# A change to a kernel

A Trainium2 kernel in Tile for eight cores. Each change is traced through the code before it is run; then its result is given, and at the end why.

## The reference

~~~python
import numpy as np
import jax
import jax.numpy as jnp
def _softmax(x, axis=-1):
    return jax.nn.softmax(x, axis=axis)
def _gelu(x):
    return jax.nn.gelu(x, approximate=True)
def _silu(x):
    return jax.nn.silu(x)
def _sigmoid(x):
    return jax.nn.sigmoid(x)
def _layernorm(x, axis=-1, eps=1e-05):
    m = jnp.mean(x, axis=axis, keepdims=True)
    v = jnp.var(x, axis=axis, keepdims=True)
    return (x - m) / jnp.sqrt(v + eps)
def _scatter_add(tgt, idx, src, axis=0):
    return tgt.at[idx].add(src)
def _segment_sum(src, seg, n):
    return jax.ops.segment_sum(src, seg, n)
kernel_name = 'mk_xattn_ffn_d1_seqx_r4_f7fc60'
def setup_float32(seed: int=0):
    np.random.seed(seed)
    _w = jnp.asarray
    def _rec_inputs():
        import jax
        import jax.numpy as jnp
        _rk = jax.random.key(0)
        x = -0.0003929 + 0.9999 * jax.random.normal(jax.random.fold_in(_rk, 1), (4, 1024, 256), jnp.float32)
        _lenS = 1024 - jax.random.randint(jax.random.fold_in(_rk, 7), (4,), 0, max(1, 1024 // 4) + 1, jnp.int32)
        _lenS2 = 154 - jax.random.randint(jax.random.fold_in(_rk, 8), (4,), 0, max(1, 154 // 4) + 1, jnp.int32)
        _ctx_768P = jax.random.normal(jax.random.fold_in(_rk, 11), (4, 16, 192), jnp.float32)
        _ctx_768c = jax.random.dirichlet(jax.random.fold_in(_rk, 511), 0.3 * jnp.ones((16,), jnp.float32), (4, 154))
        _ctx_768t = jnp.einsum('bsk,bkd->bsd', _ctx_768c, _ctx_768P)
        _ctx_768t = _ctx_768t * jax.lax.rsqrt(jnp.mean(jnp.square(_ctx_768t)) + 1e-12) * 0.953939
        ctx_768 = -0.00055796 + 0.999787 * (_ctx_768t + 0.3 * jax.random.normal(jax.random.fold_in(_rk, 611), (4, 154, 192), jnp.float32))
        return (x, ctx_768)
    x, ctx_768 = _rec_inputs()
    def _L0_xattn_setup():
        import jax, jax.numpy as jnp
        import numpy as np
        HEADS = 16
        DIM_HEAD = 64
        SCALE = DIM_HEAD ** (-0.5)
        key = jax.random.key(0)
        ks = jax.random.split(key, 6)
        B, N, C = (4, 1024, 256)
        M, Cc = (128, 192)
        inner = HEADS * DIM_HEAD
        s = lambda d: d ** (-0.5)
        return {'x': jax.random.normal(ks[0], (B, N, C), jnp.float32), 'context': jax.random.normal(ks[1], (B, M, Cc), jnp.float32), 'Wq': jax.random.normal(ks[2], (C, inner), jnp.float32) * s(C), 'Wk': jax.random.normal(ks[3], (Cc, inner), jnp.float32) * s(Cc), 'Wv': jax.random.normal(ks[4], (Cc, inner), jnp.float32) * s(Cc), 'Wo': jax.random.normal(ks[5], (inner, C), jnp.float32) * s(inner), 'bo': jnp.zeros((C,), jnp.float32)}
    _L0_xattn_all = _L0_xattn_setup()
    _L0_xattn_in = {k: v for k, v in _L0_xattn_all.items() if k in ('Wq', 'Wk', 'Wv', 'Wo', 'bo')}
    del _L0_xattn_all
    def _L0_ffn_setup():
        import jax, jax.numpy as jnp
        import numpy as np
        BLOCK = 16
        _GRID = jnp.array([0.0, 0.5, 1.0, 1.5, 2.0, 3.0, 4.0, 6.0], dtype=jnp.float32)
        _MID = jnp.array([0.25, 0.75, 1.25, 1.75, 2.5, 3.5, 5.0], dtype=jnp.float32)
        def fp4_quant_dequant(x):
            shape = x.shape
            xb = x.reshape(shape[:-1] + (shape[-1] // BLOCK, BLOCK))
            scale = jnp.max(jnp.abs(xb), axis=-1, keepdims=True) / 6.0
            scale = jnp.maximum(scale, jnp.float32(1e-12))
            xn = xb / scale
            idx = jnp.searchsorted(_MID, jnp.abs(xn))
            q = _GRID[idx] * jnp.sign(xn) * scale
            return q.reshape(shape)
        def fp4_linear(x, w):
            xq = fp4_quant_dequant(x)
            wq = fp4_quant_dequant(w)
            return jnp.einsum('bsk,nk->bsn', xq, wq)
        key = jax.random.key(0)
        k1, k2, k3, k4 = jax.random.split(key, 4)
        H, I = (256, 704)
        x = jax.random.normal(k1, (4, 1024, H), dtype=jnp.float32)
        w_gate = jax.random.normal(k2, (I, H), dtype=jnp.float32) * 0.02
        w_up = jax.random.normal(k3, (I, H), dtype=jnp.float32) * 0.02
        w_down = jax.random.normal(k4, (H, I), dtype=jnp.float32) * 0.02
        return {'x': x, 'w_gate': w_gate, 'w_up': w_up, 'w_down': w_down}
    _L0_ffn_all = _L0_ffn_setup()
    _L0_ffn_in = {k: v for k, v in _L0_ffn_all.items() if k in ('w_gate', 'w_up', 'w_down')}
    del _L0_ffn_all
    return {'x': x, 'ctx_768': ctx_768, 'L0_xattn_Wq': _L0_xattn_in['Wq'], 'L0_xattn_Wk': _L0_xattn_in['Wk'], 'L0_xattn_Wv': _L0_xattn_in['Wv'], 'L0_xattn_Wo': _L0_xattn_in['Wo'], 'L0_xattn_bo': _L0_xattn_in['bo'], 'L0_ffn_w_gate': _L0_ffn_in['w_gate'], 'L0_ffn_w_up': _L0_ffn_in['w_up'], 'L0_ffn_w_down': _L0_ffn_in['w_down']}
def reference_float32(x, ctx_768, L0_xattn_Wq, L0_xattn_Wk, L0_xattn_Wv, L0_xattn_Wo, L0_xattn_bo, L0_ffn_w_gate, L0_ffn_w_up, L0_ffn_w_down):
    import jax
    import jax.numpy as jnp
    def _L0_xattn_ref(x, context, Wq, Wk, Wv, Wo, bo):
        import jax, jax.numpy as jnp
        import numpy as np
        HEADS = 16
        DIM_HEAD = 64
        SCALE = DIM_HEAD ** (-0.5)
        B, N, _ = x.shape
        M = context.shape[1]
        q = (x @ Wq).reshape(B, N, HEADS, DIM_HEAD).transpose(0, 2, 1, 3)
        k = (context @ Wk).reshape(B, M, HEADS, DIM_HEAD).transpose(0, 2, 1, 3)
        v = (context @ Wv).reshape(B, M, HEADS, DIM_HEAD).transpose(0, 2, 1, 3)
        dots = jnp.einsum('bhnd,bhmd->bhnm', q, k) * SCALE
        attn = jax.nn.softmax(dots, axis=-1)
        out = jnp.einsum('bhnm,bhmd->bhnd', attn, v)
        out = out.transpose(0, 2, 1, 3).reshape(B, N, HEADS * DIM_HEAD)
        return out @ Wo + bo
    def _L0_ffn_ref(x, w_gate, w_up, w_down):
        import jax, jax.numpy as jnp
        import numpy as np
        BLOCK = 16
        _GRID = jnp.array([0.0, 0.5, 1.0, 1.5, 2.0, 3.0, 4.0, 6.0], dtype=jnp.float32)
        _MID = jnp.array([0.25, 0.75, 1.25, 1.75, 2.5, 3.5, 5.0], dtype=jnp.float32)
        def fp4_quant_dequant(x):
            shape = x.shape
            xb = x.reshape(shape[:-1] + (shape[-1] // BLOCK, BLOCK))
            scale = jnp.max(jnp.abs(xb), axis=-1, keepdims=True) / 6.0
            scale = jnp.maximum(scale, jnp.float32(1e-12))
            xn = xb / scale
            idx = jnp.searchsorted(_MID, jnp.abs(xn))
            q = _GRID[idx] * jnp.sign(xn) * scale
            return q.reshape(shape)
        def fp4_linear(x, w):
            xq = fp4_quant_dequant(x)
            wq = fp4_quant_dequant(w)
            return jnp.einsum('bsk,nk->bsn', xq, wq)
        gate = fp4_linear(x, w_gate)
        y = fp4_linear(x, w_up)
        h = jax.nn.silu(gate) * y
        return fp4_linear(h, w_down)
    x = x + _L0_xattn_ref(_layernorm(x, axis=-1), ctx_768, L0_xattn_Wq, L0_xattn_Wk, L0_xattn_Wv, L0_xattn_Wo, L0_xattn_bo)
    x = x + _L0_ffn_ref(_layernorm(x, axis=-1), L0_ffn_w_gate, L0_ffn_w_up, L0_ffn_w_down)
    return x
_drawn_inputs = setup_float32
def setup_float32(seed=0):
    import zlib
    import numpy as np
    out = dict(_drawn_inputs(seed))
    spreads = {'L0_xattn_bo': (0.0, 0.1)}
    factors = {}
    for name, (base, spread) in spreads.items():
        noise = np.random.default_rng([zlib.crc32(name.encode()), seed]).standard_normal(out[name].shape)
        drawn = base * np.exp(spread * noise) if base else spread * noise
        out[name] = jnp.asarray(drawn.astype(out[name].dtype))
    for name, factor in factors.items():
        out[name] = (out[name] * factor).astype(out[name].dtype)
    return out
def setup_inputs():
    return {k: jnp.asarray(v).astype(jnp.bfloat16) for k, v in setup_float32(0).items()}
def reference(**inputs):
    out = reference_float32(**{k: v.astype(jnp.float32) for k, v in inputs.items()})
    return jax.tree.map(lambda v: v.astype(jnp.bfloat16), out)
~~~

## The kernel

This version passes the check below.

~~~python
from concourse import mybir
import concourse.bass as bass
from concourse.masks import make_identity
from concourse.replica_groups import get_cc_xor_peer_info
F32 = mybir.dt.float32
BF = mybir.dt.bfloat16
U16 = mybir.dt.uint16
I32 = mybir.dt.int32
U32 = mybir.dt.uint32
ALU = mybir.AluOpType
ACT = mybir.ActivationFunctionType
AX = mybir.AxisListType
GROUP = [list(range(8))]
NA, NB, NC, W0, PM = 3, 3, 1, 6, "A"
QA, QB = 11.1 ** 0.5, 1.5 * 2.0 ** 25
OUT, NBC = (1, 0, 2, 3), 1
ORDER = """
    st0 ctxT.p ve0 ctxT.a warm1 K1.p pw0 ap0 K2.p K2.d K1.a xT0.p xT0.d K1.d warm2 q02.p st1 K2.a ctxR q02.a q01.p
    q01.a q00.p w.0 K0.p ve1 q00.a w.1 K0.a VR0.p K3.p d01.p VR0.d w.2 e010.a e011.a w.3 q03.p V1.p pw1 K0.d K3.d
    d02.p V1.a ap1 w.4 warm1 V0.p e020.a q03.d e021.a w.5 d00.p w.6 r00.p V0.a e000.a K3.a xT1.p r01.p xT1.d q11.p
    e001.a r00.a q10.p q11.a av011.p VR1.p d03.p r01.a av011.a q12.p q10.d VR1.d e030.a w.7 q12.d av000.p e031.a
    r10.p av000.a q13.p w.8 w.9 av030.p d12.p r10.a q13.a av020.p e120.a av010.p av030.d av010.a w.10 av001.p
    av020.d d11.p ws.p av031.p e121.a e111.a e110.a r11.p av001.a av021.p d10.p nm0.r nm0 ws.d av031.a pt0.p
    av021.d r11.a pt0.d av110.p nm1.r av111.p av121.p e100.a e101.a nm1 d13.p av111.d pm0.p av110.d pt1.p e131.a
    av120.p av100.p wg.s e130.a av121.a bs0 av120.a pt1.d x10.d av101.p ba0 av130.p pm1.p av130.a av100.d av101.d
    nm2.r av131.p nm2 bs1 pt2.p av131.a ba1 x11.a ve20 pw20 nm3.r nm3 xn0.d gd.0 xn1.d pt2.a xc0.0 warm4 pt3.p
    pm2.p xc0.1 xc0.2 xc0.3 bs2 pt3.a xc0.4 gd.p gd.d xc0.5 ba2 xc0.6 xc0.7 pm3.p bs3 xc0.s xc0.8 ba3 ve21 x12.a
    wg.w warm3 xqT0.p pw21 xqT0.d warm1 g110.p g100.p x13.a g111.p xn3.d g110.a xn2.d g100.a g111.a g101.p g101.a
    IF warm2 g000.p g010.p g000.a xc1.0 xc1.1 xc1.2 hm1.d xc1.3g hc1.0 xc1.4 xc1.s g010.a xc1.5 g001.p hc1.1 xc1.6
    g001.a g011.p hc1.2 xc1.7 hc1.3 g011.a hm0.g xc1.8 hc1.4a hc0.0 warm8 xqT1.p xqT1.a warm2 g210.p hc1.5t hc1.6g
    hc0.1 g311.p g300.p g210.a g310.p g311.a g300.a g301.p hc0.2 hc1.s g310.a g301.a hc0.3 hc0.4 g201.p g201.a
    g211.p hc0.5 g211.a g200.p hc1.7 hc0.6 hc0.s hc0.7g g200.a hc0.8g hc1.8 hm3.d hm2.d ht1.p ht1.a hc3.0 hc2.0
    hc3.1 hc2.1 warm3 dn1.p hc3.2 ht0.p hc3.3g hc2.2 hc2.3 dn1.a os1 hc2.4 ht0.a hc3.s hc3.4a hc2.s warm3 dn0.p
    hc2.5 hc2.6 hc2.7 hc2.8 warm3 ht2.p hc3.5t dn0.a hc3.6 ht2.d warm2 dn2.p dn2.a hc3.7 hc3.8 ht3.p ht3.d warm2
    dn3.p dn3.d
"""
def input_shard_spec():
    eight = ("core_a", "core_b", "hbm")
    return {
        "x": (("core_a", "core_b"), "hbm", None),
        "ctx_768": (("core_a", "core_b"), None, None),
        "L0_ffn_w_gate": (eight, None),
        "L0_ffn_w_up": (eight, None),
        "L0_ffn_w_down": (eight, None),
    }
def kernel(tc, ins, outs):
    nc = tc.nc
    out = outs[0]
    x, ctx = ins["x"], ins["ctx_768"]
    Wq, Wk, Wv = ins["L0_xattn_Wq"], ins["L0_xattn_Wk"], ins["L0_xattn_Wv"]
    Wo, bo = ins["L0_xattn_Wo"], ins["L0_xattn_bo"]
    wg, wu, wd = ins["L0_ffn_w_gate"], ins["L0_ffn_w_up"], ins["L0_ffn_w_down"]
    T, MR = 4, 26
    E = mybir.EngineType
    EPS = 1e-5
    def bcast(ap, n):
        return ap.unsqueeze(len(ap.shape)).broadcast_to(list(ap.shape) + [n])
    with tc.sbuf_pool(name="const", bufs=1) as cp, tc.sbuf_pool(name="work", bufs=2) as wp, \
            tc.tile_pool(name="pd", bufs=NA, space=bass.MemoryType.PSUM) as pd, \
            tc.tile_pool(name="pq", bufs=NB, space=bass.MemoryType.PSUM) as pqa, \
            tc.tile_pool(name="pf", bufs=NC, space=bass.MemoryType.PSUM) as pf, \
            tc.tile_pool(name="pj", bufs=1, space=bass.MemoryType.PSUM) as pjp, \
            nc.allow_low_precision("bf16 working precision"):
        x_sb = cp.tile([128, T, 256], BF, name="x_sb")
        xv = x[0].rearrange("(t p) c -> p t c", p=128)
        ctx_a = cp.tile([128, 192], BF, name="ctx_a")
        ctx_b = cp.tile([MR, 192], BF, name="ctx_b")
        wk_sb = cp.tile([96, 2, 1024], BF, name="wk_sb")
        wq_sb = cp.tile([128, 2, 1024], BF, name="wq_sb")
        wv_sb = cp.tile([96, 2, 1024], BF, name="wv_sb")
        wo_sb = cp.tile([128, 8, 256], BF, name="wo_sb")
        wt = cp.tile([128, 704], BF, name="wt")
        bo_sb = cp.tile([1, 256], BF, name="bo_sb")
        junk = cp.tile([128, 512], BF, name="junk")
        nc.vector.memset(junk[:], 0.0)
        nc.vector.memset(wt[64:128, :], 0.0)
        nc.vector.memset(wt[0:64, 512:704], 0.0)
        nc.sync.dma_start(out=x_sb[:, 0:2], in_=xv[:, 0:2])
        nc.scalar.dma_start(out=ctx_a[:], in_=ctx[0, 0:128, :])
        nc.sync.dma_start(out=ctx_b[:], in_=ctx[0, 128:154, :])
        nc.scalar.dma_start(out=wk_sb[:], in_=Wk.rearrange("(k p) d -> p k d", p=96))
        nc.sync.dma_start(out=x_sb[:, 2:4], in_=xv[:, 2:4])
        nc.sync.dma_start(out=wq_sb[:], in_=Wq.rearrange("(k p) d -> p k d", p=128))
        nc.sync.dma_start(out=wt[0:88, 0:256], in_=wg[:, :])
        nc.sync.dma_start(out=wt[0:88, 256:512], in_=wu[:, :])
        nc.sync.dma_start(out=wt[96:128, :], in_=wd[:, :])
        nc.sync.dma_start(out=wv_sb[:], in_=Wv.rearrange("(k p) d -> p k d", p=96))
        wo_v = Wo.rearrange("(h c e) n -> e h c n", h=16, c=8)
        for e in range(8):
            nc.sync.dma_start(out=wo_sb[16 * e:16 * (e + 1)], in_=wo_v[e])
        nc.sync.dma_start(out=bo_sb[:], in_=bo[:].unsqueeze(0))
        ident = cp.tile([128, 128], BF, name="ident")
        make_identity(nc, ident[:])
        mhalf = cp.tile([128, 1], F32, name="mhalf")
        kR = cp.tile([128, 8, 64], BF, name="kR")
        ctxR = cp.tile([96, 2, 4, 32], BF, name="ctxR")
        vM = cp.tile([128, 16, 65], BF, name="vM")
        vR = cp.tile([128, 4, 4, 65], BF, name="vR")
        w_mine = cp.tile([128, 544], BF, name="w_mine")
        ones = cp.tile([128, 128], BF, name="ones")
        nc.vector.memset(mhalf[:], -0.5)
        nc.vector.memset(kR[:], 0.0)
        nc.vector.memset(ctxR[:], 0.0)
        nc.gpsimd.memset(w_mine[64:128, 512:544], 0.0)
        nc.gpsimd.memset(vR[:], 0.0)
        nc.gpsimd.memset(vM[:, :, 64:65], 1.0)
        for j in range(4):
            nc.gpsimd.memset(vR[32 * j:32 * j + MR, :, j, 64:65], 1.0)
        nc.gpsimd.memset(ones[:], 1.0)
        pj = pjp.tile([128, 512], F32, name="pj")
        ps = {}
        A = {}
        rings = {"A": (pd, "dd"), "B": (pqa, "qa"), "C": (pf, "ff")}
        def alloc(key, ring, shape, dt):
            pool, tag = rings[ring]
            ps[key] = pool.tile(shape, dt, name=tag)
            return ps[key]
        def atom(name):
            def reg(fn):
                A[name] = fn
                return fn
            return reg
        def warm(n):
            for _ in range(n):
                nc.tensor.matmul(pj[:], lhsT=junk[:, 0:128], rhs=junk[:], start=True, stop=True)
        def sb(name, shape, dt):
            return cp.tile(shape, dt, name=name)
        xnT = sb("xnT", [128, 2, 512], BF)
        xn1 = sb("xn1", [128, T, 256], BF)
        mv1 = sb("mv1", [128, T, 2], F32)
        st1 = sb("st1", [128, T, 6], F32)
        ve1 = sb("ve1", [128, T], F32)
        rs1 = sb("rs1", [128, T], F32)
        ctxT = sb("ctxT", [96, 2, 154], BF)
        kT = sb("kT", [128, 8, 128], BF)
        attn = sb("attn", [128, T, 1024], BF)
        qTa = sb("qT", [128, 8, 512], BF)
        etMa = sb("etM", [128, 16, 512], BF)
        etRa = sb("etR", [128, 4, 512], BF)
        qTs = [qTa[:, :, 256 * i:256 * (i + 1)] for i in range(2)]
        etMs = [etMa[:, :, 256 * i:256 * (i + 1)] for i in range(2)]
        etRs = [etRa[:, :, 256 * i:256 * (i + 1)] for i in range(2)]
        rall = sb("rall", [128, T, 16], BF)
        attnU = sb("attnU", [128, T, 65, 16], BF)
        aTs = sb("aT", [128, T, 8, 128], BF)
        x1s = sb("x1s", [128, T, 256], BF)
        o_mine = sb("o_mine", [128, T, 256], BF)
        xn2s = sb("xn2s", [128, T, 256], BF)
        xqs = sb("xqs", [128, T, 256], BF)
        xqTs = sb("xqTs", [128, T, 2, 128], BF)
        gua = sb("gu", [128, T, 2, 704], BF)
        gu = [[gua[:, t, w, :] for w in range(2)] for t in range(T)]
        hsa = sb("hh", [128, T, 704], BF)
        hs = [hsa[:, t, :] for t in range(T)]
        hqs = [sb(f"hq{t}", [128, 704], BF) for t in range(T)]
        hTs = [sb(f"hT{t}", [128, 6, 128], BF) for t in range(T)]
        st2 = sb("st2", [128, T, 6], F32)
        mv2 = sb("mv2", [128, T, 2], F32)
        ve2 = sb("ve2", [128, T], F32)
        rs2 = sb("rs2", [128, T], F32)
        nb2 = sb("nb2", [128, T], F32)
        w_all = sb("w_all", [128, 8, 544], BF)
        w_q = sb("w_q", [128, 704], BF)
        wb = wt[:].rearrange("p (b j) -> p b j", j=16)
        w_amax = sb("w_amax", [128, 44], F32)
        w_s = sb("w_s", [128, 44], F32)
        w_r = sb("w_r", [128, 44], F32)
        w_n = sb("w_n", [128, 704], F32)
        w_m = sb("w_m", [128, 704], F32)
        ok = [sb(f"ok{i}", [128, 64], F32) for i in range(2)]
        ok2 = sb("ok2", [128, 64], BF)
        cnt = sb("cnt", [1, 1], I32)
        warm(W0)
        @atom("ctxT.p")
        def _():
            tp = alloc("ctxT", "C", [128, 2, 256], BF)
            for k in range(2):
                nc.tensor.transpose(tp[0:96, k, 0:128], ctx_a[:, k * 96:(k + 1) * 96], ident[:])
                nc.tensor.transpose(tp[0:96, k, 128:154], ctx_b[:, k * 96:(k + 1) * 96], ident[0:MR, 0:MR])
        @atom("ctxT.a")
        def _():
            nc.scalar.copy(ctxT[:], ps["ctxT"][0:96, :, 0:154])
        @atom("ctxR")
        def _():
            for k in range(2):
                nc.vector.tensor_copy(ctxR[:, k, :, 0:MR], ctxT[:, k, 128:154].unsqueeze(1).broadcast_to([96, 4, MR]))
        def copy(eng, dst, src):
            (nc.scalar.copy if eng == "a" else nc.vector.tensor_copy)(dst, src)
        def def_half(hh):
            T2 = (2 * hh, 2 * hh + 1)
            hs2 = slice(2 * hh, 2 * hh + 2)
            @atom(f"st{hh}")
            def _():
                for t in T2:
                    nc.vector.bn_stats(st1[:, t, :], x_sb[:, t, :])
                for t in T2:
                    nc.vector.bn_aggr(mv1[:, t, :], st1[:, t, :])
            @atom(f"ve{hh}")
            def _():
                nc.vector.tensor_scalar(ve1[:, hs2], mv1[:, hs2, 1], EPS, None, op0=ALU.add)
            @atom(f"pw{hh}")
            def _():
                nc.gpsimd.tensor_tensor(rs1[:, hs2], ve1[:, hs2], mhalf[:].broadcast_to([128, 2]), op=ALU.pow)
            @atom(f"ap{hh}")
            def _():
                for t in T2:
                    nc.vector.tensor_scalar(xn1[:, t, :], x_sb[:, t, :], mv1[:, t, 0:1], rs1[:, t:t + 1],
                                            op0=ALU.subtract, op1=ALU.mult)
            @atom(f"xT{hh}.p")
            def _():
                tp = alloc(f"xT{hh}", "C", [128, 2, 2, 128], BF)
                for u, t in enumerate(T2):
                    for k in range(2):
                        nc.tensor.transpose(tp[:, k, u, :], xn1[:, t, k * 128:(k + 1) * 128], ident[:])
            @atom(f"xT{hh}.d")
            def _():
                nc.vector.tensor_copy(xnT[:, :, hh * 256:(hh + 1) * 256], ps[f"xT{hh}"][:].rearrange("p k u n -> p k (u n)"))
            def def_g(g):
                @atom(f"q{hh}{g}.p")
                def _():
                    pq = alloc(f"q{hh}{g}", "B", [128, 2, 256], F32)
                    for i in range(2):
                        c = g * 2 + i
                        for k in range(2):
                            nc.tensor.matmul(pq[:, i, :], lhsT=wq_sb[:, k, c * 128:(c + 1) * 128],
                                             rhs=xnT[:, k, hh * 256:(hh + 1) * 256], start=(k == 0), stop=(k == 1))
                for e in "ad":
                    @atom(f"q{hh}{g}.{e}")
                    def _(e=e):
                        copy(e, qTs[hh][:, g * 2:g * 2 + 2, :], ps[f"q{hh}{g}"][:])
                c = 2 * g
                @atom(f"d{hh}{g}.p")
                def _():
                    pdd = [alloc(f"d{hh}{g}{i}", "A", [128, 2, 256], F32) for i in range(2)]
                    for u in range(2):
                        for i in range(2):
                            nc.tensor.matmul(pdd[i][:, u, :], lhsT=kT[64 * i:64 * (i + 1), c + u, :],
                                             rhs=qTs[hh][64 * i:64 * (i + 1), c + u, :], start=True, stop=True)
                for i in range(2):
                    @atom(f"e{hh}{g}{i}.a")
                    def _(i=i):
                        nc.scalar.activation(etMs[hh][:, 2 * c + i:2 * c + i + 3:2, :], ps[f"d{hh}{g}{i}"][:], ACT.Exp, scale=0.1375)
                for u in range(2):
                    @atom(f"av{hh}{g}{u}.p")
                    def _(u=u):
                        ts = slice(u * 128, (u + 1) * 128)
                        pa = alloc(f"av{hh}{g}{u}", "B", [128, 260], F32)
                        nc.tensor.matmul(pa[:], lhsT=etRs[hh][:, g, ts], rhs=vR[:, g].rearrange("p j d -> p (j d)"),
                                         start=True, stop=False, skip_group_check=True)
                        for j in range(4):
                            h = 4 * g + j
                            nc.tensor.matmul(pa[:, j * 65:(j + 1) * 65], lhsT=etMs[hh][:, h, ts], rhs=vM[:, h, :], start=False,
                                             stop=(j == 3), skip_group_check=True)
                    for e in "ad":
                        @atom(f"av{hh}{g}{u}.{e}")
                        def _(u=u, e=e):
                            copy(e, attnU[:, 2 * hh + u, :, 4 * g:4 * g + 4].rearrange("p d j -> p j d"),
                                 ps[f"av{hh}{g}{u}"][:].rearrange("p (j d) -> p j d", j=4))
            for g in range(4):
                def_g(g)
            for g2 in range(2):
                @atom(f"r{hh}{g2}.p")
                def _(g2=g2):
                    pr = alloc(f"r{hh}{g2}", "A", [128, 2, 256], F32)
                    for gi in range(2):
                        for i in range(2):
                            c = g2 * 4 + gi * 2 + i
                            nc.tensor.matmul(pr[64 * i:64 * (i + 1), gi, :], lhsT=kR[:, c, :], rhs=qTs[hh][:, c, :],
                                             start=True, stop=True)
                @atom(f"r{hh}{g2}.a")
                def _(g2=g2):
                    nc.scalar.activation(etRs[hh][:, g2 * 2:g2 * 2 + 2, :], ps[f"r{hh}{g2}"][:], ACT.Exp, scale=0.1375)
            p = hh
            @atom(f"ve2{p}")
            def _():
                nc.vector.tensor_scalar(ve2[:, hs2], mv2[:, hs2, 1], EPS, None, op0=ALU.add)
            @atom(f"pw2{p}")
            def _():
                nc.gpsimd.tensor_tensor(rs2[:, hs2], ve2[:, hs2], mhalf[:].broadcast_to([128, 2]), op=ALU.pow)
            @atom(f"nb2{p}")
            def _():
                for t in T2:
                    nc.gpsimd.tensor_scalar(nb2[:, t:t + 1], mv2[:, t, 0:1], rs2[:, t:t + 1], -1.0, op0=ALU.mult, op1=ALU.mult)
            def_quant(f"xc{p}", xqs[:, hs2, :], xn2s[:, hs2, :], 2, 16)
            @atom(f"xqT{p}.p")
            def _():
                tpx = alloc(f"xqT{p}", "C", [128, 2, 2, 128], BF)
                for u, t in enumerate(T2):
                    for k in range(2):
                        nc.tensor.transpose(tpx[:, u, k, :], xqs[:, t, k * 128:(k + 1) * 128], ident[:])
            for e in "ad":
                @atom(f"xqT{p}.{e}")
                def _(e=e):
                    copy(e, xqTs[:, hs2], ps[f"xqT{p}"][:])
        def def_k(g):
            c0 = 2 * g
            @atom(f"K{g}.p")
            def _():
                pk = alloc(f"K{g}", "B", [128, 2, 256], F32)
                for c in (c0, c0 + 1):
                    for k in range(2):
                        nc.tensor.matmul(pk[:, c - c0, 0:154], lhsT=wk_sb[:, k, c * 128:(c + 1) * 128], rhs=ctxT[:, k, :],
                                         start=(k == 0), stop=(k == 1))
            @atom(f"K{g}.a")
            def _():
                nc.scalar.copy(kT[:, c0:c0 + 2, :], ps[f"K{g}"][:, :, 0:128])
            @atom(f"K{g}.d")
            def _():
                pk = ps[f"K{g}"]
                nc.vector.tensor_copy(kR[0:64, c0:c0 + 2, 0:MR], pk[0:64, :, 128:154])
                nc.vector.tensor_copy(kR[64:128, c0:c0 + 2, 32:32 + MR], pk[64:128, :, 128:154])
        for g in range(4):
            def_k(g)
        def def_v(hf):
            @atom(f"V{hf}.p")
            def _():
                pv = alloc(f"V{hf}", "C", [128, 512], F32)
                for k in range(2):
                    nc.tensor.matmul(pv[:], lhsT=ctxT[:, k, 0:128], rhs=wv_sb[:, k, hf * 512:(hf + 1) * 512],
                                     start=(k == 0), stop=(k == 1))
            for e in "ad":
                @atom(f"V{hf}.{e}")
                def _(e=e):
                    copy(e, vM[:, hf * 8:(hf + 1) * 8, 0:64], ps[f"V{hf}"][:].rearrange("p (h d) -> p h d", d=64))
            @atom(f"VR{hf}.p")
            def _():
                pv2 = alloc(f"VR{hf}", "C", [128, 512], F32)
                for k in range(2):
                    nc.tensor.matmul(pv2[:], lhsT=ctxR[:, k].rearrange("p j m -> p (j m)"),
                                     rhs=wv_sb[:, k, hf * 512:(hf + 1) * 512], start=(k == 0), stop=(k == 1))
            for e in "ad":
                @atom(f"VR{hf}.{e}")
                def _(e=e):
                    pv4 = ps[f"VR{hf}"][:].rearrange("p (g j d) -> p g j d", g=2, j=4)
                    for j in range(4):
                        copy(e, vR[32 * j:32 * (j + 1), hf * 2:hf * 2 + 2, j, 0:64], pv4[32 * j:32 * (j + 1), :, j, :])
        for hf in range(2):
            def_v(hf)
        def def_quant(nm, dst, src, nt, B):
            amax = sb(nm + "am", [128, nt, B], F32)
            s = sb(nm + "s", [128, nt, B], F32)
            sc = sb(nm + "sc", [128, nt, B], BF)
            r = sb(nm + "r", [128, nt, B], BF)
            n = sb(nm + "n", [128, nt, 16 * B], BF)
            m = sb(nm + "m", [128, nt, 16 * B], BF)
            v = lambda ap: ap.rearrange("p t (j b) -> p t j b", j=16)
            bj = lambda ap: ap.unsqueeze(2).broadcast_to([128, nt, 16, B])
            V = nc.vector
            A[nm + ".0"] = lambda: V.tensor_reduce(out=amax[:], in_=src.rearrange("p t (j b) -> p t b j", j=16), axis=AX.X,
                                                   op=ALU.max, apply_absolute_value=True)
            A[nm + ".1"] = lambda: V.tensor_scalar(s[:], amax[:], 1.0 / 6.0, 1e-12, op0=ALU.mult, op1=ALU.max)
            A[nm + ".s"] = lambda: nc.gpsimd.tensor_copy(sc[:], s[:])
            A[nm + ".2"] = lambda: V.reciprocal(r[:], s[:])
            A[nm + ".3"] = lambda V=V: V.tensor_tensor(v(n[:]), v(src), bj(r[:]), op=ALU.mult)
            A[nm + ".4"] = lambda: V.tensor_scalar(m[:].bitcast(U16), n[:].bitcast(U16), 0x7F80, None, op0=ALU.bitwise_and)
            A[nm + ".5"] = lambda: V.tensor_scalar(m[:], m[:], 1.0, 96.0, op0=ALU.max, op1=ALU.mult)
            A[nm + ".6"] = lambda V=V: V.tensor_tensor(n[:], n[:], m[:], op=ALU.add)
            A[nm + ".7"] = lambda V=V: V.tensor_tensor(n[:], n[:], m[:], op=ALU.subtract)
            A[nm + ".8"] = lambda V=V: V.tensor_tensor(v(dst), v(n[:]), bj(sc[:]), op=ALU.mult)
            tr = sb(nm + "tr", [128, nt, 16 * B], BF)
            def tree():
                for w in (8, 4, 2, 1):
                    V.tensor_tensor(tr[:, :, 0:w * B] if w > 1 else amax[:], tr[:, :, 0:w * B], tr[:, :, w * B:2 * w * B],
                                    op=ALU.max)
            A[nm + ".0a"] = lambda: nc.scalar.activation(tr[:], src, ACT.Abs)
            A[nm + ".0t"] = tree
            A[nm + ".4a"] = lambda: nc.scalar.activation(m[:], n[:], ACT.Square, scale=QA)
            A[nm + ".5t"] = lambda: V.tensor_scalar(m[:], m[:], QB + 80.0, QB, op0=ALU.add, op1=ALU.subtract)
            for k in "3678":
                A[f"{nm}.{k}g"] = lambda f=A[f"{nm}.{k}"]: f(nc.gpsimd)
        for hh in range(2):
            def_half(hh)
        def def_tile(t):
            @atom(f"nm{t}.r")
            def _():
                nc.vector.reciprocal(rall[:, t, :], attnU[:, t, 64, :])
            @atom(f"nm{t}")
            def _():
                nc.vector.tensor_tensor(attn[:, t, :].rearrange("p (d h) -> p d h", h=16), attnU[:, t, 0:64, :],
                                        rall[:, t, :].unsqueeze(1).broadcast_to([128, 64, 16]), op=ALU.mult)
            @atom(f"pt{t}.p")
            def _():
                tpa = alloc(f"pt{t}", "C", [128, 8, 128], BF)
                for c in range(8):
                    nc.tensor.transpose(tpa[:, c, :], attn[:, t, c * 128:(c + 1) * 128], ident[:])
            for e in "ad":
                @atom(f"pt{t}.{e}")
                def _(e=e):
                    copy(e, aTs[:, t], ps[f"pt{t}"][:])
            @atom(f"pm{t}.p")
            def _():
                po = alloc(f"pm{t}", PM, [128, 256], F32)
                nc.tensor.matmul(po[:], lhsT=ident[:], rhs=x_sb[:, t, :], start=True, stop=False)
                nc.tensor.matmul(po[:], lhsT=ones[0:1, :], rhs=bo_sb[:], start=False, stop=False)
                for c in range(8):
                    nc.tensor.matmul(po[:], lhsT=aTs[:, t, c, :], rhs=wo_sb[:, c, :], start=False, stop=(c == 7))
            @atom(f"bs{t}")
            def _():
                nc.vector.bn_stats(st2[:, t, :], ps[f"pm{t}"][:])
            @atom(f"ba{t}")
            def _():
                nc.vector.bn_aggr(mv2[:, t, :], st2[:, t, :])
            @atom(f"x1{t}.a")
            def _():
                nc.scalar.copy(x1s[:, t, :], ps[f"pm{t}"][:])
            @atom(f"xn{t}.a")
            def _():
                nc.scalar.activation(xn2s[:, t, :].rearrange("p (j b) -> p b j", j=16),
                                     x1s[:, t, :].rearrange("p (b j) -> p b j", j=16), ACT.Identity,
                                     scale=rs2[:, t:t + 1], bias=nb2[:, t:t + 1])
            @atom(f"xn{t}.d")
            def _():
                nc.vector.tensor_scalar(xn2s[:, t, :].rearrange("p (j b) -> p b j", j=16),
                                        x1s[:, t, :].rearrange("p (b j) -> p b j", j=16), mv2[:, t, 0:1], rs2[:, t:t + 1],
                                        op0=ALU.subtract, op1=ALU.mult)
            @atom(f"x1{t}.d")
            def _():
                nc.vector.tensor_copy(x1s[:, t, :], ps[f"pm{t}"][:])
            def def_gate(f, w):
                @atom(f"g{t}{f}{w}.p")
                def _():
                    pg = alloc(f"g{t}{f}{w}", "A", [128, 352], F32)
                    for k in range(2):
                        col = (w * 2 + k) * 88
                        nc.tensor.matmul(pg[:].rearrange("p (r i) -> p r i", r=4), lhsT=xqTs[:, t, k, :],
                                         rhs=w_all[:, f * 4:(f + 1) * 4, col:col + 88], start=(k == 0), stop=(k == 1))
                @atom(f"g{t}{f}{w}.a")
                def _():
                    nc.scalar.activation(gu[t][w].rearrange("p (j f b) -> p f b j", j=16, f=2)[:, f],
                                         ps[f"g{t}{f}{w}"][:].rearrange("p (b j) -> p b j", j=16),
                                         ACT.Silu if w == 0 else ACT.Identity)
            for f in range(2):
                for w in range(2):
                    def_gate(f, w)
            A[f"hm{t}.g"] = lambda: nc.gpsimd.tensor_tensor(hs[t], gu[t][0], gu[t][1], op=ALU.mult)
            A[f"hm{t}.d"] = lambda: nc.vector.tensor_tensor(hs[t], gu[t][0], gu[t][1], op=ALU.mult)
            def_quant(f"hc{t}", hqs[t][:].unsqueeze(1), hs[t].unsqueeze(1), 1, 44)
            @atom(f"ht{t}.p")
            def _():
                tph = alloc(f"ht{t}", "C", [128, 6, 128], BF)
                for c in range(6):
                    w = 128 if c < 5 else 64
                    nc.tensor.transpose(tph[0:w, c, :], hqs[t][:, c * 128:c * 128 + w], ident[:])
            for e in "ad":
                @atom(f"ht{t}.{e}")
                def _(e=e):
                    copy(e, hTs[t][:, 0:5, :], ps[f"ht{t}"][:, 0:5, :])
                    copy(e, hTs[t][0:64, 5, :], ps[f"ht{t}"][0:64, 5, :])
            @atom(f"dn{t}.p")
            def _():
                pw = alloc(f"dn{t}", "B", [128, 256], F32)
                res = f"dn{t}.a" in ORDER.split()
                for c in range(6):
                    w = 128 if c < 5 else 64
                    nc.tensor.matmul(pw[:].rearrange("p (r i) -> p r i", r=8), lhsT=hTs[t][0:w, c, :],
                                     rhs=w_all[0:w, :, 352 + c * 32:352 + (c + 1) * 32], start=(c == 0), stop=(c == 5 and not res))
                if res:
                    nc.tensor.matmul(pw[:], lhsT=ident[:], rhs=x1s[:, t, :], start=False, stop=True)
            @atom(f"dn{t}.a")
            def _():
                nc.scalar.copy(o_mine[:, t, :], ps[f"dn{t}"][:])
            @atom(f"dn{t}.d")
            def _():
                nc.vector.tensor_tensor(o_mine[:, t, :], ps[f"dn{t}"][:], x1s[:, t, :], op=ALU.add)
        for t in range(T):
            def_tile(t)
        A["w.0"] = lambda: nc.vector.tensor_reduce(out=w_amax[:], in_=wb, axis=AX.X, op=ALU.max, apply_absolute_value=True)
        A["w.1"] = lambda: nc.vector.tensor_scalar(w_s[:], w_amax[:], 1.0 / 6.0, 1e-12, op0=ALU.mult, op1=ALU.max)
        A["w.2"] = lambda: nc.vector.reciprocal(w_r[:], w_s[:])
        A["w.3"] = lambda: nc.vector.tensor_scalar(w_r[:], w_r[:], 1.0 - 2.0 ** -22, None, op0=ALU.mult)
        A["w.4"] = lambda: nc.gpsimd.tensor_tensor(w_n[:].rearrange("p (b j) -> p b j", j=16), wb, bcast(w_r[:], 16), op=ALU.mult)
        A["w.5"] = lambda: nc.vector.tensor_scalar(w_m[:].bitcast(U32), w_n[:].bitcast(U32), 0x7F800000, None, op0=ALU.bitwise_and)
        A["w.6"] = lambda: nc.vector.tensor_scalar(w_m[:], w_m[:], 1.0, 1.5 * 2.0 ** 22, op0=ALU.max, op1=ALU.mult)
        A["w.7"] = lambda: nc.gpsimd.tensor_tensor(w_n[:], w_n[:], w_m[:], op=ALU.add)
        A["w.8"] = lambda: nc.gpsimd.tensor_tensor(w_n[:], w_n[:], w_m[:], op=ALU.subtract)
        @atom("w.9")
        def _():
            nc.vector.tensor_tensor(
                w_q[0:88, 0:512].rearrange("p (w j b) -> p w b j", w=2, j=16),
                w_n[0:88, 0:512].rearrange("p (w b j) -> p w b j", w=2, j=16),
                bcast(w_s[0:88, 0:32].rearrange("p (w b) -> p w b", w=2), 16), op=ALU.mult)
        @atom("w.10")
        def _():
            nc.vector.tensor_tensor(
                w_q[96:128, :].rearrange("p (j b) -> p b j", j=16),
                w_n[96:128, :].rearrange("p (b j) -> p b j", j=16),
                bcast(w_s[96:128, :], 16), op=ALU.mult)
        @atom("ws.p")
        def _():
            tp = alloc("ws", "C", [128, 544], BF)
            for i in range(4):
                nc.tensor.transpose(tp[:, i * 88:(i + 1) * 88], w_q[0:88, i * 128:(i + 1) * 128], ident[0:88, 0:88])
            for i in range(6):
                w = 128 if i < 5 else 64
                nc.tensor.transpose(tp[0:w, 352 + i * 32:352 + (i + 1) * 32], w_q[96:128, i * 128:i * 128 + w],
                                    ident[96:128, 96:128])
        @atom("ws.d")
        def _():
            nc.vector.tensor_copy(w_mine[:, 0:512], ps["ws"][:, 0:512])
            nc.vector.tensor_copy(w_mine[0:64, 512:544], ps["ws"][0:64, 512:544])
        def wgather():
            with tc.collective(replica_groups=GROUP, shared_outs=[w_all[:]], sems=1) as cc:
                cc.remote_dma_broadcast_einops(w_all[:], w_mine[:], remote_sem=cc.sems[0], repeat="R p f -> S p R f")
                yield
                cc.wait_inc(cc.sems[0], 16, acquire=[w_all[:]])
                yield
            yield
        wgen = wgather()
        A["wg.s"] = lambda: next(wgen)
        A["wg.w"] = lambda: next(wgen) and None or next(wgen)
        @atom("gd.0")
        def _():
            rv = rall[:].rearrange("p t h -> p (t h)")
            nc.gpsimd.tensor_scalar(ok[0][:], rv, 1e-30, None, op0=ALU.is_gt)
            nc.gpsimd.tensor_scalar(ok[1][:], rv, 1e30, None, op0=ALU.is_lt)
            nc.gpsimd.tensor_tensor(ok2[:], ok[0][:], ok[1][:], op=ALU.mult)
        @atom("gd.p")
        def _():
            nc.tensor.matmul(alloc("gd", "C", [1, 64], F32)[:], lhsT=ones[:, 0:1], rhs=ok2[:], start=True, stop=True)
        @atom("gd.d")
        def _():
            nc.vector.tensor_reduce(out=cnt[:], in_=ps["gd"][:], axis=AX.X, op=ALU.add)
        f_er = sb("f_er", [128, 4, 4, 32], BF)
        nc.gpsimd.memset(f_er[:], 0.0)
        def redo_tile(t):
            t1 = bass.ds(t, 1)
            nc.vector.tensor_copy(f_q[:], qTa[:, :, bass.ds(t * 128, 128)])
            nc.vector.tensor_copy(f_x[:], x_sb[:, t1, :])
            for g in range(4):
                for j in range(4):
                    h = 4 * g + j
                    i, c = h % 2, h // 2
                    hp = slice(64 * i, 64 * (i + 1))
                    pdd = pd.tile([128, 160], F32, name="dd")
                    nc.tensor.matmul(pdd[:, 0:128], lhsT=f_q[hp, c, :], rhs=kT[hp, c, :], start=True, stop=True)
                    nc.tensor.matmul(pdd[:, 128:160], lhsT=f_q[hp, c, :], rhs=kR[hp, c, 32 * i:32 * i + 32],
                                     start=True, stop=True)
                    mx = wp.tile([128, 1], F32, name="f_mx")
                    nc.vector.tensor_reduce(out=mx[:], in_=pdd[:, 0:128 + MR], axis=AX.X, op=ALU.max)
                    nc.vector.tensor_scalar(mx[:], mx[:], -0.125, None, op0=ALU.mult)
                    em = wp.tile([128, 128], BF, name="f_em")
                    nc.scalar.activation(em[:], pdd[:, 0:128], ACT.Exp, scale=0.125, bias=mx[:])
                    nc.scalar.activation(f_er[:, g, j, 0:MR], pdd[:, 128:128 + MR], ACT.Exp, scale=0.125, bias=mx[:])
                    tp = pf.tile([128, 128], BF, name="ff")
                    nc.tensor.transpose(tp[:], em[:], ident[:])
                    nc.vector.tensor_copy(f_em[:, h, :], tp[:])
                tp = pf.tile([128, 128], BF, name="ff")
                nc.tensor.transpose(tp[:], f_er[:, g].rearrange("p j m -> p (j m)"), ident[:])
                nc.vector.tensor_copy(f_et[:, g, :], tp[:])
                pa = pqa.tile([128, 260], F32, name="qa")
                nc.tensor.matmul(pa[:], lhsT=f_et[:, g, :], rhs=vR[:, g].rearrange("p j d -> p (j d)"),
                                 start=True, stop=False, skip_group_check=True)
                for j in range(4):
                    h = 4 * g + j
                    nc.tensor.matmul(pa[:, j * 65:(j + 1) * 65], lhsT=f_em[:, h, :], rhs=vM[:, h, :], start=False,
                                     stop=(j == 3), skip_group_check=True)
                nc.scalar.copy(f_au[:, :, 4 * g:4 * g + 4].rearrange("p d j -> p j d"), pa[:].rearrange("p (j d) -> p j d", j=4))
            f_r = wp.tile([128, 16], BF, name="f_r")
            nc.vector.reciprocal(f_r[:], f_au[:, 64, :])
            nc.vector.tensor_tensor(f_at[:].rearrange("p (d h) -> p d h", h=16), f_au[:, 0:64, :],
                                    f_r[:].unsqueeze(1).broadcast_to([128, 64, 16]), op=ALU.mult)
            nc.vector.tensor_copy(attn[:, t1, :], f_at[:].unsqueeze(1))
            tpa = pf.tile([128, 1, 8, 128], BF, name="ff")
            for c in range(8):
                nc.tensor.transpose(tpa[:, 0, c, :], f_at[:, c * 128:(c + 1) * 128], ident[:])
            nc.scalar.copy(f_aT[:], tpa[:, 0])
            po = pd.tile([128, 1, 256], F32, name="dd")
            nc.tensor.matmul(po[:, 0], lhsT=ident[:], rhs=f_x[:, 0, :], start=True, stop=False)
            nc.tensor.matmul(po[:, 0], lhsT=ones[0:1, :], rhs=bo_sb[:], start=False, stop=False)
            for c in range(8):
                nc.tensor.matmul(po[:, 0], lhsT=f_aT[:, c, :], rhs=wo_sb[:, c, :],
                                 start=False, stop=(c == 7))
            nc.vector.tensor_copy(x1s[:, t1, :], po[:])
            f_st = wp.tile([128, 6], F32, name="f_st")
            f_mv = wp.tile([128, 2], F32, name="f_mv")
            f_rs = wp.tile([128, 1], F32, name="f_rs")
            nc.vector.bn_stats(f_st[:], po[:, 0])
            nc.vector.bn_aggr(f_mv[:], f_st[:])
            nc.vector.tensor_copy(mv2[:, t1, :], f_mv[:].unsqueeze(1))
            nc.vector.tensor_scalar(f_rs[:], f_mv[:, 1:2], EPS, None, op0=ALU.add)
            nc.gpsimd.tensor_tensor(f_rs[:], f_rs[:], mhalf[:], op=ALU.pow)
            nc.vector.tensor_copy(rs2[:, t1], f_rs[:])
            nc.gpsimd.tensor_scalar(f_mv[:, 0:1], f_mv[:, 0:1], f_rs[:], -1.0, op0=ALU.mult, op1=ALU.mult)
            nc.vector.tensor_copy(nb2[:, t1], f_mv[:, 0:1])
            nc.scalar.activation(f_xn[:, 0].rearrange("p (j b) -> p b j", j=16), po[:, 0].rearrange("p (b j) -> p b j", j=16),
                                 ACT.Identity, scale=f_rs[:], bias=f_mv[:, 0:1])
            nc.vector.tensor_copy(xn2s[:, t1, :], f_xn[:])
            for k in [f"f_xc.{k}" for k in ("0", "1", "s", "2", "3", "4", "5", "6", "7", "8")]:
                A[k]()
            tpx = pf.tile([128, 1, 2, 128], BF, name="ff")
            for k in range(2):
                nc.tensor.transpose(tpx[:, 0, k, :], f_xq[:, 0, k * 128:(k + 1) * 128], ident[:])
            nc.vector.tensor_copy(f_xqT[:], tpx[:, 0])
            nc.vector.tensor_copy(xqTs[:, t1], f_xqT[:].unsqueeze(1))
            for f in range(2):
                for w in range(2):
                    pg = pd.tile([128, 352], F32, name="dd")
                    for k in range(2):
                        col = (w * 2 + k) * 88
                        nc.tensor.matmul(pg[:].rearrange("p (r i) -> p r i", r=4), lhsT=f_xqT[:, k, :],
                                         rhs=w_all[:, f * 4:(f + 1) * 4, col:col + 88], start=(k == 0), stop=(k == 1))
                    nc.scalar.activation(f_gu[:, w].rearrange("p (j f b) -> p f b j", j=16, f=2)[:, f],
                                         pg[:].rearrange("p (b j) -> p b j", j=16), ACT.Silu if w == 0 else ACT.Identity)
            nc.vector.tensor_copy(gua[:, t1], f_gu[:].unsqueeze(1))
            nc.vector.tensor_tensor(hsa[:, t1], f_gu[:, 0].unsqueeze(1), f_gu[:, 1].unsqueeze(1), op=ALU.mult)
        f_xqT = sb("f_xqT", [128, 2, 128], BF)
        f_gu = sb("f_gu", [128, 2, 704], BF)
        f_q = sb("f_q", [128, 8, 128], BF)
        f_x = sb("f_x", [128, 1, 256], BF)
        f_em = sb("f_em", [128, 16, 128], BF)
        f_et = sb("f_et", [128, 4, 128], BF)
        f_au = sb("f_au", [128, 65, 16], BF)
        f_at = sb("f_at", [128, 1024], BF)
        f_aT = sb("f_aT", [128, 8, 128], BF)
        f_xn = sb("f_xn", [128, 1, 256], BF)
        f_xq = sb("f_xq", [128, 1, 256], BF)
        def_quant("f_xc", f_xq[:], f_xn[:], 1, 16)
        ov = out[:, :, :].flatten().rearrange("(r t p c) -> t p r c", r=8, t=T, p=128)
        o_pc = [sb(f"o_all{i}", [128, 8, 1, 256], BF) for i in range(T)]
        def outgen():
            with tc.collective(replica_groups=GROUP, shared_outs=[o[:] for o in o_pc], sems=NBC + 2 * (T - NBC)) as cc:
                for t in OUT[:NBC]:
                    cc.remote_dma_broadcast_einops(o_pc[t][:], o_mine[:, t:t + 1, :], remote_sem=cc.sems[OUT.index(t)],
                                                   repeat="R p t f -> S p R t f")
                    yield
                peers = [0] + [get_cc_xor_peer_info(r, r).peer_dma_mask.bit_count() for r in range(1, 8)]
                for arm in tc.SwitchCoreId([E.Pool, E.SP], n=128):
                    rank = arm.logical % 8
                    to = get_cc_xor_peer_info(arm.logical, rank, node_id_4=arm.node_id_4)
                    for n, t in enumerate(OUT[NBC:]):
                        if rank == 0:
                            nc.gpsimd.tensor_copy(o_pc[t][:, 0], o_mine[:, t:t + 1, :])
                        else:
                            cc.remote_dma(o_pc[t][:, rank], o_mine[:, t:t + 1, :], remote_sem=cc.sems[NBC + 2 * n + rank // 4],
                                          pid=to.peer_pid, routing_id=to.peer_routing_id, dma_engine_mask=to.peer_dma_mask)
                    for n, t in enumerate(OUT[:NBC]):
                        cc.wait_inc(cc.sems[n], 16, acquire=[o_pc[t][:]])
                        if rank == 0:
                            nc.sync.dma_start(out=ov[t], in_=o_pc[t][:, :, 0])
                    if rank == 0:
                        for n, t in enumerate(OUT[NBC:]):
                            for half in range(2):
                                hr = slice(4 * half, 4 * half + 4)
                                cc.wait_inc(cc.sems[NBC + 2 * n + half], sum(peers[hr]), acquire=[o_pc[t][:, hr]])
                                nc.sync.dma_start(out=ov[t][:, hr], in_=o_pc[t][:, hr, 0])
            yield
        ogen = outgen()
        for t in OUT[:NBC]:
            A[f"os{t}"] = lambda: next(ogen)
        def run(name):
            if name.startswith("warm"):
                warm(int(name[4:]))
            else:
                A[name]()
        with tc.manual_schedule(engines={E.PE, E.Activation, E.DVE, E.Pool}):
            names = ORDER.split()
            at = names.index("IF")
            for name in names[:at]:
                run(name)
            with tc.If(nc.values_load(cnt[:], engines=[E.PE, E.Activation, E.DVE, E.Pool, E.SP], min_val=0, max_val=8192) < 9000,
                       preferred_fallthrough_block=None):
                with tc.For_i(0, T) as t:
                    redo_tile(t)
            for name in names[at + 1:]:
                run(name)
            next(ogen)
~~~

## The check

Each version is built for the chip and then run in the instruction-level simulator with its race detector on. The run must end, and the outputs must be finite and agree with the reference within bounds. A version can fail by a data race, a semaphore race, a deadlock, NaN or inf, wrong values, a read of memory that it has not written, or a refusal by the build. The simulator fills memory that was never written with NaN and refuses most reads of bytes that still belong to an earlier tile. Tile gives a tile its slot at its first write; tiles of one tag take their slots in the order in which the code first writes them, while other ready work may be reordered; a deadlock over slots is found when the kernel is built. The race detector takes semaphore waits and drains, with what follows from them, as order. Queue order serves between TensorE's matmuls and transposes, except in the row-tile case below; on another engine it does not order a compute instruction's write after an earlier compute instruction's read, whatever the distance. It also counts as data races, when nothing orders them, two engines on one PSUM bank and 32-partition quadrant, reads included; two matmuls from different row tiles of one tiling mode into one bank and quadrant; and two Pool instructions in which different Q7 cores both read or both write the same 16 partitions, the cores being counted from each operand's start partition. A wait on an engine's compute instruction covers its earlier compute instructions. Most reads of SBUF or PSUM bytes last written under another tensor's name are refused, padding included.

## Change 1, to the kernel above

~~~diff
--- before.py
+++ after.py
@@ -31,8 +31,8 @@
     hc0.1 g311.p g300.p g210.a g310.p g311.a g300.a g301.p hc0.2 hc1.s g310.a g301.a hc0.3 hc0.4 g201.p g201.a
     g211.p hc0.5 g211.a g200.p hc1.7 hc0.6 hc0.s hc0.7g g200.a hc0.8g hc1.8 hm3.d hm2.d ht1.p ht1.a hc3.0 hc2.0
     hc3.1 hc2.1 warm3 dn1.p hc3.2 ht0.p hc3.3g hc2.2 hc2.3 dn1.a os1 hc2.4 ht0.a hc3.s hc3.4a hc2.s warm3 dn0.p
-    hc2.5 hc2.6 hc2.7 hc2.8 warm3 ht2.p hc3.5t dn0.a hc3.6 ht2.d warm2 dn2.p dn2.a hc3.7 hc3.8 ht3.p ht3.d warm2
-    dn3.p dn3.d
+    hc2.5 hc2.6 hc2.7 hc2.8 warm3 ht2.p hu2.p hc3.5t dn0.a hc3.6 ht2.a hu2.d warm1 dn2.p du2.p dn2.a hc3.7 hc3.8
+    ht3.p hu3.p ht3.a hu3.d warm1 dn3.p du3.p dn3.d
 """
 def input_shard_spec():
     eight = ("core_a", "core_b", "hbm")
@@ -239,7 +239,7 @@
                 for i in range(2):
                     @atom(f"e{hh}{g}{i}.a")
                     def _(i=i):
-                        nc.scalar.activation(etMs[hh][:, 2 * c + i:2 * c + i + 3:2, :], ps[f"d{hh}{g}{i}"][:], ACT.Exp, scale=0.1375)
+                        nc.scalar.activation(etMs[hh][:, 2 * c + i:2 * c + i + 3:2, :], ps[f"d{hh}{g}{i}"][:], ACT.Exp, scale=0.125)
                 for u in range(2):
                     @atom(f"av{hh}{g}{u}.p")
                     def _(u=u):
@@ -269,7 +269,7 @@
                                              start=True, stop=True)
                 @atom(f"r{hh}{g2}.a")
                 def _(g2=g2):
-                    nc.scalar.activation(etRs[hh][:, g2 * 2:g2 * 2 + 2, :], ps[f"r{hh}{g2}"][:], ACT.Exp, scale=0.1375)
+                    nc.scalar.activation(etRs[hh][:, g2 * 2:g2 * 2 + 2, :], ps[f"r{hh}{g2}"][:], ACT.Exp, scale=0.125)
             p = hh
             @atom(f"ve2{p}")
             def _():
@@ -435,27 +435,39 @@
             A[f"hm{t}.g"] = lambda: nc.gpsimd.tensor_tensor(hs[t], gu[t][0], gu[t][1], op=ALU.mult)
             A[f"hm{t}.d"] = lambda: nc.vector.tensor_tensor(hs[t], gu[t][0], gu[t][1], op=ALU.mult)
             def_quant(f"hc{t}", hqs[t][:].unsqueeze(1), hs[t].unsqueeze(1), 1, 44)
-            @atom(f"ht{t}.p")
-            def _():
-                tph = alloc(f"ht{t}", "C", [128, 6, 128], BF)
-                for c in range(6):
+            split = f"hu{t}.p" in ORDER.split()
+            cut = 3 if split else 6
+            def turn(tph, c0, c1):
+                for c in range(c0, c1):
                     w = 128 if c < 5 else 64
-                    nc.tensor.transpose(tph[0:w, c, :], hqs[t][:, c * 128:c * 128 + w], ident[:])
-            for e in "ad":
-                @atom(f"ht{t}.{e}")
-                def _(e=e):
-                    copy(e, hTs[t][:, 0:5, :], ps[f"ht{t}"][:, 0:5, :])
-                    copy(e, hTs[t][0:64, 5, :], ps[f"ht{t}"][0:64, 5, :])
-            @atom(f"dn{t}.p")
-            def _():
-                pw = alloc(f"dn{t}", "B", [128, 256], F32)
-                res = f"dn{t}.a" in ORDER.split()
-                for c in range(6):
+                    nc.tensor.transpose(tph[0:w, c - c0, :], hqs[t][:, c * 128:c * 128 + w], ident[:])
+            def evac(e, tph, c0, c1):
+                n = min(c1, 5) - c0
+                copy(e, hTs[t][:, c0:c0 + n, :], tph[:, 0:n, :])
+                if c1 == 6:
+                    copy(e, hTs[t][0:64, 5, :], tph[0:64, n, :])
+            def down(c0, c1):
+                pw, res = ps[f"dn{t}"], f"dn{t}.a" in ORDER.split()
+                for c in range(c0, c1):
                     w = 128 if c < 5 else 64
                     nc.tensor.matmul(pw[:].rearrange("p (r i) -> p r i", r=8), lhsT=hTs[t][0:w, c, :],
                                      rhs=w_all[0:w, :, 352 + c * 32:352 + (c + 1) * 32], start=(c == 0), stop=(c == 5 and not res))
-                if res:
+                if res and c1 == 6:
                     nc.tensor.matmul(pw[:], lhsT=ident[:], rhs=x1s[:, t, :], start=False, stop=True)
+            @atom(f"ht{t}.p")
+            def _():
+                turn(alloc(f"ht{t}", "C", [128, cut, 128], BF), 0, cut)
+            @atom(f"hu{t}.p")
+            def _():
+                turn(alloc(f"hu{t}", "A", [128, 3, 128], BF), 3, 6)
+            for e in "ad":
+                A[f"ht{t}.{e}"] = lambda e=e: evac(e, ps[f"ht{t}"], 0, cut)
+                A[f"hu{t}.{e}"] = lambda e=e: evac(e, ps[f"hu{t}"], 3, 6)
+            @atom(f"dn{t}.p")
+            def _():
+                alloc(f"dn{t}", "B", [128, 256], F32)
+                down(0, cut)
+            A[f"du{t}.p"] = lambda: down(3, 6)
             @atom(f"dn{t}.a")
             def _():
                 nc.scalar.copy(o_mine[:, t, :], ps[f"dn{t}"][:])
@@ -657,7 +669,7 @@
             at = names.index("IF")
             for name in names[:at]:
                 run(name)
-            with tc.If(nc.values_load(cnt[:], engines=[E.PE, E.Activation, E.DVE, E.Pool, E.SP], min_val=0, max_val=8192) < 9000,
+            with tc.If(nc.values_load(cnt[:], engines=[E.PE, E.Activation, E.DVE, E.Pool, E.SP], min_val=0, max_val=8192) < 8192,
                        preferred_fallthrough_block=None):
                 with tc.For_i(0, T) as t:
                     redo_tile(t)
~~~

### Trace

1. Hunks in order.
   - ORDER tail: `ht2.d`/`ht3.d` become `.a`. Atoms `hu2`, `du2`, `hu3`, `du3` are added, and two `warm2` become `warm1`.
   - `e*.a`: Exp scale 0.1375 becomes 0.125 (etM).
   - `r*.a`: the same change (etR).
   - `def_tile`: transposes, evacuation and down projection go through `turn`, `evac`, `down`. `hu` takes ring A (tag dd), `ht` stays on C (ff), `dn` on B (qa).
   - `tc.If` threshold: 9000 becomes 8192.

2. Which way does the branch go now? `ok2` is 128 by 64 of 0/1, so `gd.p` sums 128 partitions into 64 columns and `gd.d` adds them. All good gives 128·64 = 8192, exact in fp32 and as int32. Before, 8192 < 9000 was true and the redo always ran. Now 8192 < 8192 is false, so it is skipped when every `rall` lies between 1e-30 and 1e30. `rall` is 1/sum of 154 exponentials of q·k/8, with x normalised and Wq, Wk scaled by d^-0.5, so logits are of order one to ten and the bounds hold. The redo is skipped.

3. The redo therefore no longer repairs the fast path. Is the fast path right by itself? The reference has SCALE = 64^-0.5 = 0.125. The old 0.1375 was wrong there and was hidden by the redo's own 0.125; both Exp sites are now 0.125, so main and remainder keys agree in scale.

4. Head indexing of the fast scores. For g=1, c=2: `pdd[i][:, u]` uses kT chunk c+u, rows 64i, which is head 2(c+u)+i = 4+2u+i. The write slice `2c+i : 2c+i+3 : 2` gives 4+i and 6+i. For g=3: 12+i, 14+i. The two row tiles i=0 and i=1 write separate tiles, so separate banks.

5. Remainder keys. `r` uses c = g2·4+gi·2+i, output rows 64i. kR columns 0..25 hold head 2c and 32..57 head 2c+1, so group rows 32j hold head 4g+j: i=1 gives j=2,3. Padding rows give exp(0)=1. Does this pollute the sum? vR is zeroed and its ones go only to `32*j:32*j+MR`; ctxR padding is zero, so VR rows 26..31 are zero. Nothing is added.

6. Output layout. `attn` index is d·16+h. Wo's view "(h c e) n" with d = 8c+e places row e·16+h in chunk c, and (8c+e)·16+h = 128c+16e+h. It matches.

7. Are all buffers that the redo filled also filled without it? x1s: `x10.d x11.a x12.a x13.a`. xn2s: `xn0.d xn1.d xn3.d xn2.d`, with mv2 from ba0..3 and rs2 from pw20, pw21 before use. xqs: xc0 before IF, xc1.0 to xc1.8 with xc1.s after it. xqTs: `xqT0.d`, `xqT1.a`. gua: tile 1 has 100,101,110,111 before IF; tile 0 has 000,010,001,011; tile 2 has 200,201,210,211; tile 3 has 300,301,310,311. hs: hm1.d, hm0.g, hm3.d, hm2.d. `nb2` is read only by `xn*.a`, which ORDER lacks; its `nb2` atoms are unused too. No read depends on the redo.

8. Order before IF for attention inputs. av011.p needs r00.a, VR0.d and V0.a; all stand earlier. av030.p needs r01.a, VR1.d, V1.a; earlier as well. nm0.r follows av000.a, av030.d, av010.a, av020.d; nm2.r follows av110.d, av120.a, av130.a, av100.d; nm3.r follows av111.d, av121.a, av101.d, av131.a. Each denominator is complete when inverted.

9. Numbers. The fast path takes exponentials without subtracting the maximum; bf16 has fp32's exponent range, so relative error is unchanged. xn2 is taken from bf16 x1s rather than fp32 PSUM, so a few fp4 roundings can flip. Such flips are sparse, and the FFN weights are small (0.02). The exact bounds are not printed, so a small risk stays.

10. The split. For t=2, `split` is true, cut=3. `turn(…,0,3)` writes tph[0..2]; hu's turn c=3,4,5 writes tph[0],[1],[0:64,2]. `evac(0,3)`: n=min(3,5)-0=3, columns 0:3, no tail. `evac(3,6)`: n=2, columns 3:5, then hTs[0:64,5] from tph[0:64,2]. Partitions 64..127 of slot 2 are neither written nor read. For t=0,1: cut=6, n=5, tail tph[0:64,5]: the former code exactly.

11. Accumulation of `dn2`. `down(0,3)`: start at c=0, no stop. `down(3,6)`: c=3,4,5 without start, then identity times x1s with stop, since `dn2.a` is in ORDER. Tile 3: no residual on PE, stop at c=5, `dn3.d` adds x1s. Could another `first_mm` clear that bank's bits between? `dn2.p du2.p` are adjacent on PE, and the same for 3; the Trainium skill's PSUM page makes the clear reach only one bank, and no other tile lives there. The tail `c1 == 6` fires once per tile.

12. Slots. Ring A has 3: hu2 follows the twelve post-IF gate tiles, all with `.a` evacuations earlier on ACT; the last is g200.a, well before. hu3 is the next. Ring C: ht2 after ht0 (`ht0.a` earlier); ht3 after `ht2.a`, which precedes `ht3.p`. Ring B: dn1, dn0, dn2, dn3; dn3 reuses a slot evacuated earlier. PE waits on ht2.a and hu2.d; does ACT or DVE wait on a later PE atom first? ACT: dn0.a (dn0.p earlier), ht2.a. DVE: hc3.5t, hc3.6, hu2.d. hc3.6 needs hc3.5t, which needs hc3.4a earlier on ACT. No cycle.

13. Concurrent evacuation. ACT reads bank ff, DVE a dd bank, and they write disjoint columns of hTs[2]; PE meanwhile writes pj or a qa bank. No shared bank and quadrant. bf16 reads and transposes are legal; each run is 128 elements, even, so paired writes land in place. hu is 768 bytes, under 2 KiB.

14. Names and closures. `split`, `cut`, `evac`, `down` are locals of each `def_tile(t)` call, and e is bound by default. Names hu2.p, hu2.d, du2.p, ht2.a all exist in A before `run`. `ps["dn2"]` is set by dn2.p before du2.p.

15. Skipped branch and synchronisation. Tile generates waits for the If unit; how it settles counts on the untaken side is not printed. All five engines load cnt, including SP. os1 and the rest of its collective follow unchanged, with dn2.a and dn3.d before the last `next(ogen)`.

16. Weighing. No certain fault appears. The riskiest new access is the attention result of the fast path reaching the output unrepaired, closed by `scale=0.125` in both Exp atoms. Next is `down(3, 6)` continuing an open group, closed by `start=(c == 0)`. What remains is fp4 rounding against unseen bounds and the untaken If. A pass is expected.

Verdict before the run: it passes the check (chance of passing: 90 in 100).

### Result

The version passed the check.

## Why change 1 passed

A near version gave wrong values:

~~~text
AssertionError: relative error 2.440226e-02 > 2e-2
assert 0.02440225933444611 < 0.02
~~~

From that version to this one (the hunks that bear on the fault; 2 others are left out):

~~~diff
--- before.py
+++ after.py
@@ -240,5 +240,5 @@
                     @atom(f"e{hh}{g}{i}.a")
                     def _(i=i):
-                        nc.scalar.activation(etMs[hh][:, 2 * c + i:2 * c + i + 3:2, :], ps[f"d{hh}{g}{i}"][:], ACT.Exp, scale=0.1375)
+                        nc.scalar.activation(etMs[hh][:, 2 * c + i:2 * c + i + 3:2, :], ps[f"d{hh}{g}{i}"][:], ACT.Exp, scale=0.125)
                 for u in range(2):
                     @atom(f"av{hh}{g}{u}.p")
@@ -270,5 +270,5 @@
                 @atom(f"r{hh}{g2}.a")
                 def _(g2=g2):
-                    nc.scalar.activation(etRs[hh][:, g2 * 2:g2 * 2 + 2, :], ps[f"r{hh}{g2}"][:], ACT.Exp, scale=0.1375)
+                    nc.scalar.activation(etRs[hh][:, g2 * 2:g2 * 2 + 2, :], ps[f"r{hh}{g2}"][:], ACT.Exp, scale=0.125)
             p = hh
             @atom(f"ve2{p}")
~~~

The change makes the repair conditional. `gd.p` and `gd.d` count 128·64 = 8192 good reciprocals. `< 9000` was therefore always true and `redo_tile` always recomputed tiles 0 to 3; `< 8192` is false when every reciprocal is in bounds. From then on the fast path's own attention reaches the output, so its softmax scale must be right. The reference has `SCALE = DIM_HEAD ** (-0.5)`, that is 0.125, and both fast Exp sites now say `scale=0.125`.

The threshold hunk is not among the lines printed as differing between the near version and this one, and a redo that ran would have overwritten what 0.1375 gave. So the near version already skips the redo while both Exp atoms keep `scale=0.1375`, a tenth too large. Its message, relative error 2.440226e-02 against 2e-2, fits a slightly sharpened softmax. The two hunks left out are not printed as bearing on the fault; in this version the split of the transposes and of the down projection keeps the same columns and the same sums, so it does not explain the error.

In the passing kernel before the change 0.1375 stood too. It was harmless there because the redo used its own 0.125 and rewrote `attn`, `x1s`, `mv2`, `rs2`, `xn2s`, `xqTs`, `gua` and `hsa`. The rule that decides comes from the code: the reference's scale.

On a chip. No chip run of this version is shown, and a pass in the simulator leaves that open.

The trace in hindsight. Step 3 decided it: the redo no longer repairs the fast path, and its 0.1375 had been hidden by the redo's 0.125. Step 2's count, 128·64 = 8192, recounts correctly.



Step 9 rested on bounds not printed in the text; the near message now shows 2e-2, and the pass settles that rounding through bf16 `x1s` stays inside it. Step 2 estimated the logits instead of computing them; the pass fits the skip but does not show which way the branch went. Step 15 left the untaken If open, and the pass shows nothing failing there in the simulator. A run of the redo on a truly bad count is not shown.

To carry over. When a change turns an always-run recomputation into a conditional one, check each constant of the path it used to overwrite against the reference, here the Exp scale for both the main and the remainder keys.
